# A change to a kernel

A Trainium2 kernel in raw Bass. Each change is traced through the code before it is run; then its result is given, and at the end why.

## The inputs

From the reference program:

~~~python
kernel_name = 'mk_adaln_d1_jaxref_r8_71baa8'
_drawn_inputs = setup_inputs
def setup_inputs(seed: int=0):
    np.random.seed(seed)
    _w = jnp.asarray
    def _L0_attn_setup():
        import jax, jax.numpy as jnp
        import numpy as np
        HIDDEN = 256
        KEY = 256
        EPS = 1e-05
        key = jax.random.key(seed)
        k1, k2, k3 = jax.random.split(key, 3)
        B, S = (4, 256)
        x = jax.random.normal(k1, (B, S, HIDDEN), dtype=jnp.float32)
        bq = 1.0 / np.sqrt(HIDDEN)
        qkv = jax.random.uniform(k2, (HIDDEN, KEY * 3), minval=-bq, maxval=bq, dtype=jnp.float32)
        bo = 1.0 / np.sqrt(KEY)
        o_proj = jax.random.uniform(k3, (KEY, HIDDEN), minval=-bo, maxval=bo, dtype=jnp.float32)
        gamma = jnp.ones((HIDDEN,), dtype=jnp.float32)
        beta = jnp.zeros((HIDDEN,), dtype=jnp.float32)
        return {'x': x, 'qkv': qkv, 'o_proj': o_proj, 'gamma': gamma, 'beta': beta}
    _L0_attn_in = _L0_attn_setup()
    def _L0_ffn_setup():
        import jax, jax.numpy as jnp
        import numpy as np
        TOP_K = 4
        key = jax.random.key(seed)
        ks = jax.random.split(key, 8)
        B, S, D, E, H, HS = (2, 256, 256, 16, 128, 512)
        scaled = lambda k, shape, fan: jax.random.normal(k, shape, jnp.float32) * fan ** (-0.5)
        return {'x': jax.random.normal(ks[0], (B, S, D), jnp.float32), 'w_router': scaled(ks[1], (D, E), D), 'we1': scaled(ks[2], (E, D, H), D), 'we3': scaled(ks[3], (E, D, H), D), 'we2': scaled(ks[4], (E, H, D), H), 'ws1': scaled(ks[5], (D, HS), D), 'ws3': scaled(ks[6], (D, HS), D), 'ws2': scaled(ks[7], (HS, D), HS)}
    _L0_ffn_in = _L0_ffn_setup()
    _L0_c = _w((lambda *s: np.random.randn(*s).astype(np.float32) * 0.05)(2, 256))
    _L0_wmod = _w((lambda *s: np.random.randn(*s).astype(np.float32) * 0.05)(256, 6 * 256) * 256 ** (-0.5))
    _d = {'L0_attn_x': _L0_attn_in['x'], 'L0_attn_qkv': _L0_attn_in['qkv'], 'L0_attn_o_proj': _L0_attn_in['o_proj'], 'L0_attn_gamma': _L0_attn_in['gamma'], 'L0_attn_beta': _L0_attn_in['beta'], 'L0_ffn_w_router': _L0_ffn_in['w_router'], 'L0_ffn_we1': _L0_ffn_in['we1'], 'L0_ffn_we3': _L0_ffn_in['we3'], 'L0_ffn_we2': _L0_ffn_in['we2'], 'L0_ffn_ws1': _L0_ffn_in['ws1'], 'L0_ffn_ws3': _L0_ffn_in['ws3'], 'L0_ffn_ws2': _L0_ffn_in['ws2'], 'L0_c': _L0_c, 'L0_wmod': _L0_wmod}
    _x0 = _d['L0_attn_x']
    _d['L0_attn_x'] = jax.random.normal(jax.random.fold_in(jax.random.key(seed), 1), (2, 1024, 256), dtype=_x0.dtype)
    del _x0
    return _d
def setup_inputs(seed=0):
    import zlib
    import numpy as np
    out = dict(_drawn_inputs(seed))
    spreads = {'L0_attn_gamma': (1.0, 0.6), 'L0_attn_beta': (0.0, 0.8)}
    factors = {'L0_attn_qkv': 5.127,
     'L0_attn_o_proj': 5.288,
     'L0_ffn_w_router': 3.585,
     'L0_ffn_we1': 3.366,
     'L0_ffn_we3': 3.273,
     'L0_ffn_we2': 3.227,
     'L0_ffn_ws1': 7.321,
     'L0_ffn_ws3': 6.899,
     'L0_ffn_ws2': 6.845}
    for name, (base, spread) in spreads.items():
        noise = np.random.default_rng([zlib.crc32(name.encode()), seed]).standard_normal(out[name].shape)
        drawn = base * np.exp(spread * noise) if base else spread * noise
        out[name] = jnp.asarray(drawn.astype(out[name].dtype))
    for name, factor in factors.items():
        out[name] = (out[name] * factor).astype(out[name].dtype)
    return out
~~~

## The kernel

This version passes the check below. Parts that the changes do not touch are left out, as marked.

~~~python
from contextlib import ExitStack
import concourse.bass as bass
from concourse import mybir
F32 = mybir.dt.float32
F32R = mybir.dt.float32r
I32 = mybir.dt.int32
U32 = mybir.dt.uint32
ALU = mybir.AluOpType
ACT = mybir.ActivationFunctionType
AX = mybir.AxisListType
PE_ENGINE, SP_ENGINE, DVE_ENGINE = mybir.EngineType.PE, mybir.EngineType.SP, mybir.EngineType.DVE
P = 128
D = 256
DC = D // P
B, S = 2, 1024
T = B * S
NT = S // P
TILES = B * NT
# ... lines 19 to 26 left out
BT = TB // P
# ... lines 28 to 37 left out
FIRST = -5
LAST = TILES
KEY_SLOTS = NT + 2
# ... lines 41 to 49 left out
LOAD_OF = {e: n for n, (first, end) in enumerate(LOADS) for e in range(first, end)}
# ... lines 51 to 64 left out
def slot_of(t):
    return t if t < KEY_SLOTS else t - KEY_SLOTS
def key_runs(first, end):
    runs = []
    for t in range(first, end):
        if runs and slot_of(t) == runs[-1][1] + runs[-1][2]:
            runs[-1][2] += 1
        else:
            runs.append([t - first, slot_of(t), 1])
    return runs
def units_of(t):
    row, i = divmod(t, NT)
    first = row * UNITS + (i if i < BT else BT + 2 * (i - BT))
    return [(first + n // BT, n, min(BT, i + 1 - n)) for n in range(0, i + 1, BT)]
UNITS = BT + 2 * (NT - BT)
PT_RING = 3
def tile_of_unit(u):
    row, v = divmod(u, UNITS)
    return row * NT + (v if v < BT else BT + (v - BT) // 2)
NG = TILES // BT
# ... lines 85 to 94 left out
POWERS = {}
for _group in (g for s in range(FIRST, LAST + 2) for g in norms_of(s)):
    _count = len(set(POWERS.values())) + 1
    for _norm in _group:
        POWERS[_norm] = _count
# ... lines 100 to 106 stand in the diff
    ctx = ExitStack()
    with ctx:
        def sem(name):
            return ctx.enter_context(nc.semaphore(name))
        ORIGIN = (nc.sbuf_base + 31) // 32 * 32
# ... lines 112 to 114 left out
        def at(name, where, shape, dt=F32):
# ... lines 116 to 134 left out
        xn = at("xn", A + 8192, [P, 2, D])
        xf = at("xf", A + 8704, [P, 2, DC, P])
# ... lines 137 to 172 left out
        xs_own = [at(f"xs_own{n}", where, [P, ROW]) for n, where in enumerate(
# ... lines 174 to 176 left out
        y_in = [at(f"y_in{k}", where, [P, TILES, D]) for k, where in enumerate(
# ... lines 178 to 180 left out
        ident = sb("ident", [P, P])
# ... lines 182 to 188 left out
        earlier = sb("earlier", [P, P])
# ... lines 190 to 193 left out
        h2f = sb("h2f", [P, 2, DC, P])
# ... lines 195 to 230 left out
        places = sb("places", [1, 2 * NTL + NTL], I32)
        assert ORIGIN + 4 * free[0] <= nc.sbuf_usable_end, (ORIGIN + 4 * free[0], nc.sbuf_usable_end)
        def r_part(at_, n):
            return rpool[:, at_:at_ + n]
        KS = KEY_SLOTS * P
# ... lines 236 to 243 stand in the diff
        pT_lo = r_part(12800, 1536).rearrange("p (u k) -> p u k", k=BANK)
        wqk_hi = r_part(14336, 512).rearrange("p (c d) -> p c d", c=DC)
# ... lines 246 to 259 stand in the diff
            return ps[:, 2 * (t % 2):2 * (t % 2) + 2, :].rearrange("p b n -> p (b n)")[:, 0:(t % NT + 1) * P]
        def pv_out(t):
            if t == TILES - 1:
                return ps[:, Y1, 0:D]
            return ps[:, 2 * (t % 2) + 1, 0:D]
        LG_AT, RANK_AT, COUNT_AT = D, D + 4 * E, D + 8 * E
        def pv_side(t, at_, n):
            bank = Y1 if t == TILES - 1 else 2 * (t % 2) + 1
# ... lines 268 to 284 left out
        s_wqk_hi, s_wqk_lo, s_wvo_hi, s_wvo_lo = (sem(n) for n in ("wqk_hi", "wqk_lo", "wvo_hi", "wvo_lo"))
        tl = {n: sem("t_" + n) for n in (
            "bn1", "stat1", "u", "h", "bn2", "stat2", "xlo", "negmax", "vqlo", "ptlo", "rinv", "x1", "bn3", "stat3",
            "hlo",
            "shift2", "shift3", "rmul", "resid", "z2", "h2row", "lg",
            "xT", "vq", "scores", "pT", "h2T", "pv",
            "xn", "xf", "xhi", "exp", "vqhi", "pthi", "h2f", "hhi")}
        s_veps, s_rstd = sem("variance_eps"), sem("inverse_std")
        s_q, s_qhi, s_qlo = (sem(n) for n in ("query_mm", "query_hi", "query_lo"))
        def inverted(eng, n, t):
            eng.wait_ge(s_rstd, POWERS[n, t])
        def done(eng, stage_, t):
            if t >= 0:
                eng.wait_ge(tl[stage_], t + 1)
        s_rt, s_shifted, s_rexp, s_lg_mm, s_rank_read = (sem(n) for n in (
            "router_chain", "shifted", "router_exp", "last_logits_mm", "rank_read"))
# ... lines 301 to 311 left out
        s_rxT, s_rxhi, s_rxlo, s_rgu, s_rsilu, s_rg, s_rgT, s_rghi, s_rglo, s_rdown, s_ry = (sem("r_" + n) for n in (
            "xT", "xhi", "xlo", "gate_up", "silu", "g", "gT", "ghi", "glo", "down", "y"))
# ... lines 314 to 318 left out
        def load_routed(eng, first, end, sem_):
            for c in range(DC):
                rows = slice(c * P, (c + 1) * P)
# ... lines 322 to 338 left out
        def _(sp):
            with nc.allow_non_contiguous_dma(reason="small column loads"):
                sp.dma_start(cols[:, 2:2 + B, :], c_in.rearrange("b (c p) -> p b c", p=P)).then_inc(s_ld_c, 16)
            def token_tile(t):
                done(sp, "resid", t - 4)
                sp.dma_start(x_in[:, t % 4, :], x_t[t // NT, t % NT]).then_inc(s_x[t % 4], 16)
# ... lines 345 to 433 left out
        def _(pool):
            nc.gpsimd.memset(eps[:], EPS).then_inc(s_eps, 1)
            nc.gpsimd.memset(ident[:], 1.0).then_inc(s_const, 1)
# ... lines 437 to 478 left out
            def mean_shift(n, t):
                j = place_of(n, t)
                inverted(pool, n, t)
                nc.gpsimd.tensor_scalar(shift[:, n - 1, t % 4:t % 4 + 1], mv[:, n - 1, j, 0:1],
                                        rstd[:, n - 1, j:j + 1], -1.0, ALU.mult, ALU.mult
                                        ).then_inc(tl[f"shift{n}"], 1)
            def residual(t):
                done(pool, "h", t)
                if t % NT == 0:
                    pool.wait_ge(s_ga, t // NT + 1)
                nc.gpsimd.tensor_tensor(x1[:, t, :], h[:, t % 2, :], mod_a[:, t // NT, 2 * D:3 * D], ALU.mult
                                        ).then_inc(tl["rmul"], 1)
                done(pool, "rmul", t)
                nc.gpsimd.tensor_tensor(x1[:, t, :], x1[:, t, :], x_in[:, t % 4, :], ALU.add
                                        ).then_inc(tl["resid"], 1)
# ... lines 494 to 536 left out
        def _(act):
# ... lines 538 to 542 left out
            def load_table(func):
                act.wait_ge(s_eps, 1)
                if tables[0]:
                    act.wait_ge(s_table, tables[0])
                nc.scalar.activation(table_out[:], eps[:], func).then_inc(s_table, 1)
                tables[0] += 1
# ... lines 549 to 551 left out
            nc.scalar.activation(silu_c[:], cols[:, 2:4, :], ACT.Silu).then_inc(s_siluc, 1)
# ... lines 553 to 556 left out
            nc.scalar.activation(ident_r[:], ident[:], ACT.Copy).then_inc(s_constr, 1)
            nc.scalar.activation(mask_r[:], mask_raw[:], ACT.Copy).then_inc(s_constr, 1)
            act.wait_ge(s_wt_mm, 1)
            nc.scalar.activation(wT_sb[:, 0, :, :], ps[:, 6, :].rearrange("p (k c) -> p k c", k=DC), ACT.Copy
                                 ).then_inc(s_wt_a, 1)
            act.wait_ge(s_wt_mm, 3)
            nc.scalar.activation(wT_sb[:, 2, :, :], ps[:, 5, :].rearrange("p (k c) -> p k c", k=DC), ACT.Copy
                                 ).then_inc(s_wt_a, 1)
            act.wait_ge(s_wqk_mm, 1)
            nc.scalar.activation(wqk_hi, ps[:, 6, :].rearrange("p (c d) -> p c d", c=DC), ACT.Copy,
                                 scale=D ** -0.5).then_inc(s_wqk_hi, 1)
            def wvo_copy():
                act.wait_ge(s_wvo_mm, 1)
                nc.scalar.activation(wT_sb[:, 2, :, :], ps[:, 7, :].rearrange("p (c d) -> p c d", c=DC), ACT.Copy
                                     ).then_inc(s_wvo_raw, 1)
            def wvo_split(b):
                act.wait_ge(s_wvf, b + 1)
                nc.scalar.activation(wvo_hi[:, b, :, :], wT_sb[:, b, :, :], ACT.Copy).then_inc(s_wvo_hi, 1)
            def gate_a_copy():
                act.wait_ge(s_ga_mm, 2)
                nc.scalar.activation(mod_a[:, 1, 2 * D:3 * D], ps[:, 3, 0:D], ACT.Copy).then_inc(s_ga_raw, 1)
            def gate_b_copy():
                act.wait_ge(s_gb_mm, 2)
                nc.scalar.activation(gate_b[:], ps[:, 5, :].rearrange("p (b d) -> p b d", b=B), ACT.Copy
                                     ).then_inc(s_gb_raw, 1)
            def split_shared(e):
                act.wait_ge(s_ld_s, 5 * 16)
                act.wait_ge(s_wvo_lo, B)
                nc.scalar.activation(w_hi_s[:, e, 0:W2], w_raw_s[:, e, 0:W2], ACT.Copy).then_inc(s_whi_s, 1)
            def split_routed(e):
                act.wait_ge(s_ld_w[LOAD_OF[e]], 5 * 16)
                done(act, "pv", TILES - 1)
                nc.scalar.activation(w_hi_r[:, e, :], w_raw_r[:, e, :], ACT.Copy).then_inc(s_whi_r, 1)
            def silu_step(n):
                bank, whole = unit(n)
                act.wait_ge(s_ab, n + 1)
                if n < 2:
                    done(act, "vq", TILES - 1)
                elif n != UNITS_FIRST:
                    act.wait_ge(s_y, before_unit(n) + 1)
                if n == UNITS_FIRST + 1:
                    act.wait_ge(s_shared, UNITS_FIRST // SH)
                nc.scalar.activation(whole, ps[:, bank, :], ACT.Silu).then_inc(s_silu, 1)
            def router_exp(g):
                act.wait_ge(s_shifted, g + 1)
                nc.scalar.activation(cw[:], cw[:], ACT.Exp).then_inc(s_rexp, 1)
            def norm2(t):
                j = place_of(3, t)
                done(act, "shift3", t)
                if t == TILES - 1:
                    act.wait_ge(s_regions, 16 * 5)
                nc.scalar.activation(hrow[:, t, 0:D], x1[:, t, :], ACT.Identity, scale=rstd[:, 2, j:j + 1],
                                     bias=shift[:, 2, t % 4:t % 4 + 1]).then_inc(tl["z2"], 1)
            def norm2_cols(t):
                done(act, "h2T", t)
                done(act, "hlo", t - 2)
                if t == 0:
                    act.wait_ge(s_cols, 1)
                for c in range(DC):
                    last = nc.scalar.activation(h2f[:, t % 2, c, :], ps[:, Y0, c * P:(c + 1) * P], ACT.Identity,
                                                scale=mod_cols[:, t // NT, 1, c:c + 1],
                                                bias=mod_cols[:, t // NT, 0, c:c + 1])
                last.then_inc(tl["h2f"], 1)
            def norm2_hi(t):
                b, j = divmod(t, BT)
                done(act, "h2f", t)
                nc.scalar.activation(h2T_hi[:, b, :, j * P:(j + 1) * P], h2f[:, t % 2, :, :], ACT.Copy
                                     ).then_inc(tl["hhi"], 1)
            def norm2_rows(t):
                done(act, "h2T", t + 1)
                nc.scalar.activation(hrow[:, t, 0:D], ps[:, Y0, D:2 * D], ACT.Copy).then_inc(tl["h2row"], 1)
            def norm1_rows(t):
                done(act, "shift2", t)
                done(act, "xT", t - 2)
# ... lines 631 to 665 stand in the diff
                    if t == 0:
                        act.wait_ge(s_ld_cols, 32)
                    done(act, "xlo", t - 2)
                    for c in range(DC):
                        last = nc.scalar.activation(xf[:, t % 2, c, :], ps[:, Y0, c * P:(c + 1) * P], ACT.Identity,
                                                    scale=cols[:, 0, c:c + 1], bias=cols[:, 1, c:c + 1])
                    last.then_inc(tl["xf"], 1)
                    done(act, "xf", t)
                    if t >= KEY_SLOTS:
# ... lines 675 to 680 stand in the diff
                    if t >= 2:
                        done(act, "pT", units_of(t - 2)[-1][0])
                    done(act, "rinv", t - 4)
                    nc.scalar.activation(probs[:, t % 2, 0:(t % NT + 1) * P], score_banks(t), ACT.Exp,
                                         bias=negmax[:, t % 4:t % 4 + 1],
# ... lines 686 to 704 stand in the diff
                    norm1_rows(s + 3)
                if s == -2:
                    wvo_split(0)
                    load_table(ACT.Exp)
                if s == 5:
                    wvo_split(1)
                if s - 1 in RANKED_AT and s < LAST:
                    router_exp(RANKED_AT.index(s - 1))
                if 12 <= s < 12 + SH:
                    split_shared(s - 12)
            norm2(TILES - 2)
            norm2_cols(TILES - 3)
            norm2_rows(TILES - 4)
            silu_step(1)
            norm2(TILES - 1)
            norm2_cols(TILES - 2)
            norm2_rows(TILES - 3)
            norm2_hi(TILES - 3)
            norm2_hi(TILES - 2)
            splits = {3: [0, 1], 4: [2, 3], 5: [4, 5], 6: [6, 7], 7: [8, 9], 8: [10, 11], 9: [12], 10: [13, 14], 11: [15]}
            for n in range(2, UNITS_FIRST):
                silu_step(n)
                if n == 2:
                    norm2_cols(TILES - 1)
                    norm2_rows(TILES - 2)
                    norm2_hi(TILES - 1)
                if n == 3:
                    norm2_rows(TILES - 1)
                if n == 2:
                    router_exp(NG - 1)
                    load_table(ACT.Silu)
                for e in splits.get(n, []):
                    split_routed(e)
            def x_hi(n):
                act.wait_ge(s_rxT, n + 1)
                nc.scalar.activation(xT_hi[:, n % 2].rearrange("p i c t -> p (i c t)"), ps[:, 6 + n % 2, :], ACT.Copy
                                     ).then_inc(s_rxhi, 1)
            def g_rows_hi(n):
                act.wait_ge(s_rgT, n + 1)
                nc.scalar.activation(gT_hi[:, n % 2].rearrange("p i t -> p (i t)"), ps[:, 2 + n % 2, 0:2 * P],
                                     ACT.Copy).then_inc(s_rghi, 1)
            def silu_rows(n):
                act.wait_ge(s_rgu, n + 1)
                nc.scalar.activation(r_silu[:, n % 2], ps[:, n % 2, :].rearrange("p (i w) -> p i w", i=2)[:, :, 0:H],
                                     ACT.Silu).then_inc(s_rsilu, 1)
            def y_rows(n):
# ... lines 751 to 754 left out
                nc.scalar.activation(y_sb[:, r].rearrange("p i d -> p (i d)"), ps[:, 4 + n % 2, :], ACT.Copy
                                     ).then_inc(s_ry, 1)
            silu_step(UNITS_FIRST)
# ... lines 758 to 769 left out
            for n in range(UNITS_FIRST + 1, UNITS_SH):
                silu_step(n)
        @block.vector
        def _(dve):
# ... lines 774 to 818 left out
            def wqk_split():
                dve.wait_ge(s_wqk_hi, 1)
                nc.vector.scalar_tensor_tensor(out=wqk_lo, in0=ps[:, 6, :].rearrange("p (c d) -> p c d", c=DC),
                                               scalar=D ** -0.5, in1=wqk_hi.bitcast(F32), op0=ALU.mult,
                                               op1=ALU.subtract).then_inc(s_wqk_lo, 1)
            def wvo_gate(b):
                dve.wait_ge(s_wvo_raw, 1)
                dve.wait_ge(s_ga, b + 1)
                for c in range(DC):
                    last = nc.vector.tensor_tensor(wT_sb[:, b, c, :], wT_sb[:, 2, c, :], mod_a[:, b, 2 * D:3 * D],
                                                   ALU.mult)
                last.then_inc(s_wvf, 1)
            def wvo_split(b):
                dve.wait_ge(s_wvo_hi, b + 1)
                nc.vector.tensor_tensor(wvo_lo[:, b, :, :], wT_sb[:, b, :, :], wvo_hi[:, b, :, :].bitcast(F32),
                                        ALU.subtract).then_inc(s_wvo_lo, 1)
# ... lines 835 to 845 left out
            def stats(n, src, t):
                done(dve, f"stat{n}", t - 4)
                nc.vector.bn_stats(bn[:, n - 1, place_of(n, t), :], src).then_inc(tl[f"bn{n}"], 1)
            def stats_end(n, t, read_by):
# ... lines 850 to 852 left out
                    inverted(dve, n, t - 4)
                nc.vector.bn_aggr(mv[:, n - 1, place_of(n, t), :], bn[:, n - 1, place_of(n, t), :]).then_inc(tl[f"stat{n}"], 1)
            def x_lo(t):
                at = slot_of(t) * P
                done(dve, "xhi", t)
# ... lines 858 to 874 stand in the diff
                tok = slice(j * P, (j + 1) * P)
                nc.vector.tensor_tensor(h2T_lo[:, b, :, tok], h2f[:, t % 2, :, :],
                                        h2T_hi[:, b, :, tok].bitcast(F32), ALU.subtract).then_inc(tl["hlo"], 1)
            chain = [0]
            def link(ins):
# ... lines 880 to 886 left out
            def logits(t):
                if t < TILES - 3:
                    done(dve, "pv", t + 3)
                    src = pv_side(t + 3, LG_AT, E)
                else:
                    dve.wait_ge(s_lg_mm, t - (TILES - 3) + 1)
                    src = ps[:, Y1, LG_AT + (t - (TILES - 4)) * E:LG_AT + (t - (TILES - 4) + 1) * E]
                nc.vector.tensor_copy(lg[:, t // BT % 2, t % BT, :], src).then_inc(tl["lg"], 1)
            def route_choose(g):
# ... lines 896 to 902 left out
                nc.vector.tensor_tensor(cw[:], mine, top8[:, :, 0:1].broadcast_to(full), ALU.subtract
# ... lines 904 to 927 left out
            def rank_read(g):
                dve.wait_ge(s_rank_mm, g + 1)
                if g < NG - 1:
                    done(dve, "pv", RANKED_AT[g])
                src = ps[:, Y1, RANK_AT:RANK_AT + BT * E] if g == NG - 1 else pv_side(RANKED_AT[g], RANK_AT, BT * E)
# ... lines 933 to 935 left out
            def route_slots(g):
                tiles = slice(g * BT, (g + 1) * BT)
                def end_of(m, i):
                    return m[:, tiles, D:ROW].rearrange("p t (e two) -> p t e two", two=2)[:, :, :, i]
# ... lines 940 to 961 left out
            def route_places():
                count, tiles_of, upto, from_, past, own, a1, a2 = (tb[:, n, :] for n in range(8))
                dve.wait_ge(s_rank_mm, NG)
                dve.wait_ge(s_slots, NG)
# ... lines 966 to 1001 left out
                nc.vector.tensor_tensor(tv[:, 8:9], tv[:, 3:4], tv[:, 4:5], ALU.subtract).then_inc(s_tv, 1)
# ... lines 1003 to 1028 left out
            def split_shared(e):
                dve.wait_ge(s_whi_s, e + 1)
                nc.vector.tensor_tensor(w_lo_s[:, e, 0:W2], w_raw_s[:, e, 0:W2], w_hi_s[:, e, 0:W2].bitcast(F32),
                                        ALU.subtract).then_inc(s_wlo_s, 1)
            def split_routed(e):
                dve.wait_ge(s_whi_r, e + 1)
                nc.vector.tensor_tensor(w_lo_r[:, e, :], w_raw_r[:, e, :], w_hi_r[:, e, :].bitcast(F32),
                                        ALU.subtract).then_inc(s_wlo_r, 1)
# ... lines 1037 to 1090 left out
            def residual_scaled(t):
                done(dve, "resid", t - 1)
                nc.vector.tensor_tensor(x1[:, t, :], h[:, t % 2, :], mod_a[:, t // NT, 2 * D:3 * D], ALU.mult
                                        ).then_inc(tl["rmul"], 1)
            def residual_added(t):
                done(dve, "rmul", t)
                nc.vector.tensor_tensor(x1[:, t, :], x1[:, t, :], x_in[:, t % 4, :], ALU.add
                                        ).then_inc(tl["resid"], 1)
# ... lines 1099 to 1101 left out
            def norm1_centred(c):
                done(dve, "stat1", c)
                done(dve, "resid", c - 2)
                done(dve, "xn", c - 2)
                if c % NT == 0:
                    dve.wait_ge(s_mod1, 2 * (c // NT + 1))
                nc.vector.scalar_tensor_tensor(out=h[:, c % 2, :], in0=x_in[:, c % 4, :],
                                               scalar=mv[:, 0, c % 4, 0:1], in1=mod_a[:, c // NT, D:2 * D],
                                               op0=ALU.subtract, op1=ALU.mult).then_inc(tl["u"], 1)
            def norm1_scaled(c):
                inverted(dve, 1, c)
                done(dve, "u", c)
                nc.vector.scalar_tensor_tensor(out=h[:, c % 2, :], in0=h[:, c % 2, :],
                                               scalar=rstd[:, 0, c % 4:c % 4 + 1], in1=mod_a[:, c // NT, 0:D],
                                               op0=ALU.mult, op1=ALU.add).then_inc(tl["h"], 1)
# ... lines 1117 to 1137 left out
            x_lo(0)
# ... lines 1139 to 1142 left out
            x_lo(1)
# ... lines 1144 to 1148 left out
            norm1_centred(3)
            stats1(4)
            norm1_scaled(3)
            stats_end(1, 4, "u")
            stats2(3)
# ... lines 1154 to 1159 stand in the diff
                        done(dve, "pthi", u)
                        nc.vector.tensor_tensor(pT_lo[:, u % PT_RING, 0:n * P], ps[:, X0 + u % 2, 0:n * P],
                                                pT_hi[:, u % PT_RING, 0:n * P].bitcast(F32), ALU.subtract
                                                ).then_inc(tl["ptlo"], 1)
                t = s
                if 0 <= t < TILES:
                    done(dve, "scores", t)
                    done(dve, "exp", t - 4)
                    nc.vector.tensor_reduce(negmax[:, t % 4:t % 4 + 1], score_banks(t), AX.X, ALU.max,
                                            negate=True).then_inc(tl["negmax"], 1)
                if s == LAST:
                    g_step(0)
                a, c = s + 5, s + 4
                if a < TILES:
                    stats1(a)
                if c < TILES:
# ... lines 1176 to 1182 stand in the diff
                t = s - 1
                if 0 <= t < TILES:
                    done(dve, "exp", t)
                    done(dve, "x1", t - 4)
                    nc.vector.reciprocal(rinv[:, t % 4:t % 4 + 1], rowsum[:, t % 4:t % 4 + 1]
                                         ).then_inc(tl["rinv"], 1)
# ... lines 1189 to 1193 left out
                if 0 <= t < TILES:
# ... lines 1195 to 1200 left out
                    done(dve, "pv", t)
                    nc.vector.scalar_tensor_tensor(out=x1[:, t, :], in0=pv_out(t),
                                                   scalar=rinv[:, t % 4:t % 4 + 1], in1=x1[:, t, :],
                                                   op0=ALU.mult, op1=ALU.add).then_inc(tl["x1"], 1)
# ... lines 1205 to 1242 left out
            route_choose(NG - 1)
            route_count(NG - 1)
            g_step(3)
            rank_read(NG - 1)
            route_slots(NG - 1)
            norm2_lo(TILES - 1)
            splits = {4: [0, 1, 2], 5: [3, 4], 6: [5, 6], 7: [7, 8, 9], 8: [10, 11], 9: [12], 10: [13, 14], 11: [15]}
            for n in range(SH, UNITS_FIRST):
# ... lines 1251 to 1259 left out
                for e in splits.get(n, []):
# ... lines 1261 to 1331 left out
        def _(pe):
            def split3(dst, w, x_, first, last):
                nc.tensor.matmul(dst, w[0], x_[0], start=first, stop=False)
                nc.tensor.matmul(dst, w[0], x_[1], start=False, stop=False)
                return nc.tensor.matmul(dst, w[1], x_[0], start=False, stop=last)
# ... lines 1337 to 1390 left out
            def transpose_back(t):
                if t < TILES:
                    done(pe, "z2", t)
                    done(pe, "xf", min(t + 5, TILES - 1))
                done(pe, "h2f", t - 1)
                done(pe, "h2row", t - 2)
                if t < TILES:
                    for c in range(DC):
                        last = nc.tensor.transpose(ps[:, Y0, c * P:(c + 1) * P], hrow[:, t, c * P:(c + 1) * P],
                                                   ident[:])
                if t > 0:
                    for c in range(DC):
                        last = nc.tensor.transpose(ps[:, Y0, D + c * P:D + (c + 1) * P], h2f[:, (t - 1) % 2, c, :],
                                                   ident[:])
                last.then_inc(tl["h2T"], 1)
            def logits(t, to):
                done(pe, "h2f", t)
                if t == 0:
                    pe.wait_ge(s_ld_wr, 16)
                for c in range(DC):
                    last = nc.tensor.matmul(to, h2f[:, t % 2, c, :], wr[:, c, :], start=(c == 0), stop=(c == DC - 1))
# ... lines 1412 to 1425 left out
            def tile_places():
                pe.wait_ge(s_carry, NG)
                nc.tensor.matmul(ps[:, Y1, COUNT_AT:COUNT_AT + E], ones[:], carry[:, NG % 2, :], start=True, stop=True)
            def tile_values():
                pe.wait_ge(s_tv, 1)
                for n, what in enumerate((5, 7, 6, 8, 2)):
                    last = nc.tensor.matmul(ps[:, Y0, n * NTL:(n + 1) * NTL], tv[:, what:what + 1].broadcast_to((P, P)),
                                            ident[:, 0:NTL], start=True, stop=True)
                last.then_inc(s_places_mm, 1)
            def gate_up(n):
# ... lines 1436 to 1439 left out
                elif n == 1:
                    done(pe, "exp", TILES - 1)
                first = unit(n)[0]
                for bank, to in ((first, w1_at), (first + 1, w3_at)):
                    if n == 0 and to is w3_at:
                        done(pe, "x1", TILES - 2)
                    for c in range(DC):
                        cols_ = slice(to(c), to(c) + H)
                        last = split3(ps[:, bank, :], (w_hi_s[:, e, cols_], w_lo_s[:, e, cols_]),
                                      (h2T_hi[:, b, c, :], h2T_lo[:, b, c, :]), c == 0, c == DC - 1)
                last.then_inc(s_ab, 1)
            def down(n, tiles=range(BT)):
                b, e = divmod(n, SH)
                pe.wait_ge(s_g, n + 1)
                for j in tiles:
# ... lines 1455 to 1457 left out
                    tok = slice(j * P, (j + 1) * P)
                    last = nc.tensor.matmul(to, unit(n)[1][:, tok], w_raw_s[:, e, W2:WX],
                                            start=(e == 0 and b < NB - 1 and j % 2 == 0), stop=(e == SH - 1),
                                            skip_group_check=True)
                if BT - 1 in tiles or n == UNITS_SH - 1:
                    last.then_inc(s_y, 1)
            def place_sum(k, first):
                pe.wait_ge(s_yin[max(k, 1) - 1][NB - 1], 32 if k < 2 else 16)
                for j in range(BT):
# ... lines 1467 to 1472 stand in the diff
                    gate_a()
                if s == 0:
                    gate_b(0)
                    gate_b(1)
                t = s - 1
                if 0 <= t < TILES:
# ... lines 1479 to 1481 left out
                        pe.wait_ge(s_gb_raw, 1)
                    done(pe, "exp", t)
                    for u, first, n in units_of(t):
                        done(pe, "ptlo", u - 2)
                        for j in range(n):
# ... lines 1487 to 1498 stand in the diff
                        pe.wait_ge(s_mod1, 2)
                    if t == 1:
                        pe.wait_ge(s_ga, 1)
                    row0, i = t // NT * NT, t % NT
                    for first in range(0, i + 1, BT):
                        end = min(first + BT, i + 1)
                        dst = ps[:, 2 * (t % 2) + first // BT, :]
                        own = end == i + 1
                        if first > 0:
                            done(pe, "x1", t - 2)
                        for off, slot, n in key_runs(row0 + first, row0 + end):
                            masked = own and first + off + n == end
# ... lines 1511 to 1539 stand in the diff
                        pe.wait_ge(s_wvo_lo, t // NT + 1)
                    tok = slice(slot_of(t) * P, (slot_of(t) + 1) * P)
                    def values(bank):
                        for c in range(DC):
                            last = split3(ps[:, bank, 0:D], (xnT_hi[:, c, tok], xnT_lo[:, c, tok]),
                                          (wvo_hi[:, t // NT, c, :], wvo_lo[:, t // NT, c, :]), c == 0, c == DC - 1)
                        return last
                    def queries():
                        for m in range(DC):
                            for c in range(DC):
                                last = split3(ps[:, Y1, D + m * P:D + (m + 1) * P],
                                              (wqk_hi[:, c, m * P:(m + 1) * P], wqk_lo[:, c, m * P:(m + 1) * P]),
                                              (xnT_hi[:, c, tok], xnT_lo[:, c, tok]), c == 0, c == DC - 1)
                        return last
                    if t in QUERY_FIRST:
# ... lines 1555 to 1558 left out
                        values(QUERY_FIRST[t]).then_inc(tl["vq"], 1)
                    else:
                        values(Y1)
                        queries().then_inc(tl["vq"], 1)
                if s == LAST:
# ... lines 1564 to 1566 left out
                if 0 <= t < TILES:
                    done(pe, "x1", t - 2)
                    if t == 0:
                        pe.wait_ge(s_mod1, 4)
                    if t == 1:
                        pe.wait_ge(s_ga_raw, 1)
                    if t in RANKED_AT:
# ... lines 1574 to 1579 stand in the diff
                        for j in range(n):
                            slot = slot_of(row0 + first + j)
                            last = split3(pv_out(t),
                                          [m[:, u % PT_RING, j * P:(j + 1) * P] for m in (pT_hi, pT_lo)],
                                          [m[:, slot, :] for m in (v_hi, v_lo)],
                                          first + j == 0, first + j == i)
                    last.then_inc(tl["pv"], 1)
                if 0 <= s - 3 and s < LAST:
                    transpose_back(s - 3)
                if s == LAST - 1:
                    done(pe, "exp", TILES - 2)
                    gate_up(0)
            def last_logits(t):
                done(pe, "x1", TILES - 1)
                done(pe, "lg", t - 1)
                logits(t, ps[:, Y1, LG_AT + (t - (TILES - 4)) * E:LG_AT + (t - (TILES - 4) + 1) * E]
# ... lines 1596 to 1599 left out
            for n in range(2, UNITS_FIRST):
# ... lines 1601 to 1608 left out
                if n == 4:
                    done(pe, "lg", TILES - 1)
                    tile_places()
                    rank(NG - 1, ps[:, Y1, RANK_AT:RANK_AT + BT * E])
                if n == 7:
                    done(pe, "h2row", TILES - 1)
# ... lines 1615 to 1627 left out
            def rows_back(n):
# ... lines 1629 to 1631 left out
                for i in tiles_of(n):
                    for c in range(DC):
                        last = nc.tensor.transpose(ps[:, 6 + n % 2, (i * DC + c) * P:(i * DC + c + 1) * P],
                                                   rows_of(n)[i][:, c * P:(c + 1) * P], ident[:])
                last.then_inc(s_rxT, 1)
            def rows_gate_up(n, of):
# ... lines 1638 to 1643 left out
                for i in tiles_of(n):
                    for c in range(DC):
                        last = split3(ps[:, n % 2, i * D:(i + 1) * D],
# ... lines 1647 to 1650 left out
            def g_back(n):
# ... lines 1652 to 1654 left out
                for i in tiles_of(n):
                    last = nc.tensor.transpose(ps[:, 2 + n % 2, i * P:(i + 1) * P], r_g[:, n % 2, i, :], ident[:])
# ... lines 1657 to 1721 left out
~~~

## The check

Each version is built for the chip and then run in the instruction-level simulator with its race detector on. The run must end, and the outputs must be finite and agree with the reference within bounds. A version can fail by a data race, a semaphore race, a deadlock, NaN or inf, wrong values, a read of memory that it has not written, or a refusal by the build. The simulator fills memory that was never written with NaN and refuses most reads of bytes that still belong to an earlier tile.

## Change 1, to the kernel above

~~~diff
--- before.py
+++ after.py
@@ -100,7 +100,9 @@
 def place_of(n, t):
     return (t + n - 1) % 4
 UNITS_FIRST = 12
+EARLY = 3
 QUERY_FIRST = {1: 3, 2: 3, 3: 1}
+SINGLE = 4
 def adaln_block(nc, x, qkv, o_proj, gamma, beta, w_router, we1, we3, we2, ws1, ws3, ws2, c_in, wmod, out):
     xg = nc.dram_tensor("xg_rows", (XG_ROWS, ROW), F32, kind="Internal").ap()
     yb = nc.dram_tensor("y_rows", (Y_ROWS, D), F32, kind="Internal").ap()
@@ -236,8 +238,8 @@
         V_HI, Q_HI, V_LO, Q_LO = 0, KEY_SLOTS * D, KEY_SLOTS * D + 2 * D, 2 * KEY_SLOTS * D + 2 * D
         v_hi = r_part(V_HI, KEY_SLOTS * D).rearrange("p (t d) -> p t d", d=D)
         v_lo = r_part(V_LO, KEY_SLOTS * D).rearrange("p (t d) -> p t d", d=D)
-        qT_hi = r_part(Q_HI, 2 * D).rearrange("p (s c t) -> p s c t", s=2, c=DC)
-        qT_lo = r_part(Q_LO, 2 * D).rearrange("p (s c t) -> p s c t", s=2, c=DC)
+        qT_hi = r_part(Q_HI, 2 * D).rearrange("p (c s t) -> p c s t", s=2, c=DC)
+        qT_lo = r_part(Q_LO, 2 * D).rearrange("p (c s t) -> p c s t", s=2, c=DC)
         xnT_hi = r_part(6144, DC * KS).rearrange("p (c t) -> p c t", c=DC)
         xnT_lo = r_part(8704, DC * KS).rearrange("p (c t) -> p c t", c=DC)
         pT_hi = r_part(11264, 1536).rearrange("p (u k) -> p u k", k=BANK)
@@ -246,14 +248,17 @@
         wqk_lo = r_part(14848, 512).rearrange("p (c d) -> p c d", c=DC)
         wvo_hi = r_part(15360, 1024).rearrange("p (b c d) -> p b c d", b=B, c=DC)
         wvo_lo = r_part(16384, 1024).rearrange("p (b c d) -> p b c d", b=B, c=DC)
-        def vq(v0, q0, t):
-            at = v0 + slot_of(t) * D
-            apart = q0 + t % 2 * D - at
-            return r_part(at, 2 * apart).rearrange("p (two x) -> p two x", two=2)[:, :, 0:D]
+        def pair_of(v0, q0, n):
+            return r_part(q0, 2 * D) if n % 2 == 0 else r_part(v0 + slot_of(n - 1) * D, 2 * D)
+        def keys_at(n):
+            at = slot_of(n) * P
+            return slice(at, at + 2 * P)
         def v_of(v0, t):
             return r_part(v0 + slot_of(t) * D, D)
         def q_of(q0, t):
-            return r_part(q0 + t % 2 * D, D)
+            return r_part(q0, 2 * D).rearrange("p (c s t) -> p c s t", s=2, c=DC)[:, :, t % 2, :]
+        def y1_queries():
+            return ps[:, Y1, D:2 * D].rearrange("p (c t) -> p c t", c=DC)
         ps = ctx.enter_context(nc.psum_tensor("ps", [P, 8, BANK], F32))
         X0, Y0, Y1, TR = 4, 6, 7, 6
         def score_banks(t):
@@ -631,35 +636,7 @@
                 nc.scalar.activation(xn[:, t % 2, :], h[:, t % 2, :], ACT.Identity,
                                      scale=rstd[:, 1, place_of(2, t):place_of(2, t) + 1], bias=shift[:, 1, t % 4:t % 4 + 1]
                                      ).then_inc(tl["xn"], 1)
-            for s in range(FIRST, LAST + 1):
-                if s == -2:
-                    wvo_copy()
-                if s == 1:
-                    gate_b_copy()
-                if 0 <= s - 4:
-                    norm2_cols(s - 4)
-                if s == LAST:
-                    norm2(s - 3)
-                    norm2_rows(s - 5)
-                t = s - 1
-                if 0 <= t < TILES:
-                    for u, first, n in units_of(t):
-                        done(act, "pT", u)
-                        if u >= PT_RING:
-                            done(act, "pv", tile_of_unit(u - PT_RING))
-                        nc.scalar.activation(pT_hi[:, u % PT_RING, 0:n * P], ps[:, X0 + u % 2, 0:n * P],
-                                             ACT.Copy).then_inc(tl["pthi"], 1)
-                if s == LAST:
-                    router_exp(NG - 2)
-                    load_table(ACT.Silu)
-                    silu_step(0)
-                if 0 <= s - 5 and s < LAST:
-                    norm2_rows(s - 5)
-                if 0 <= s - 3 and s < LAST:
-                    norm2(s - 3)
-                if 0 <= s - 4:
-                    norm2_hi(s - 4)
-                t = s + 2
+            def columns(t):
                 if 0 <= t < TILES:
                     at = slot_of(t) * P
                     done(act, "xT", t)
@@ -675,6 +652,38 @@
                         done(act, "scores", NT - 1)
                     nc.scalar.activation(xnT_hi[:, :, at:at + P], xf[:, t % 2, :, :], ACT.Copy
                                          ).then_inc(tl["xhi"], 1)
+            for s in range(FIRST, LAST + 1):
+                if s == -2:
+                    wvo_copy()
+                if s == 1:
+                    gate_b_copy()
+                if 0 <= s - 4:
+                    norm2_cols(s - 4)
+                if s == LAST:
+                    norm2(s - 3)
+                    norm2_rows(s - 5)
+                if 0 <= s - 5 and s < LAST:
+                    norm2_rows(s - 5)
+                if EARLY <= s:
+                    columns(s + 2)
+                t = s - 1
+                if 0 <= t < TILES:
+                    for u, first, n in units_of(t):
+                        done(act, "pT", u)
+                        if u >= PT_RING:
+                            done(act, "pv", tile_of_unit(u - PT_RING))
+                        nc.scalar.activation(pT_hi[:, u % PT_RING, 0:n * P], ps[:, X0 + u % 2, 0:n * P],
+                                             ACT.Copy).then_inc(tl["pthi"], 1)
+                if s == LAST:
+                    router_exp(NG - 2)
+                    load_table(ACT.Silu)
+                    silu_step(0)
+                if 0 <= s - 3 and s < LAST:
+                    norm2(s - 3)
+                if 0 <= s - 4:
+                    norm2_hi(s - 4)
+                if s < EARLY:
+                    columns(s + 2)
                 t = s
                 if 0 <= t < TILES:
                     done(act, "negmax", t)
@@ -686,19 +695,22 @@
                                          accum_out=rowsum[:, t % 4:t % 4 + 1]).then_inc(tl["exp"], 1)
                 t = s + 1
                 if 0 <= t < TILES:
-                    if t in QUERY_FIRST:
+                    if t == 0:
+                        done(act, "vq", 0)
+                        nc.scalar.activation(q_of(Q_HI, 0), y1_queries(), ACT.Copy).then_inc(s_qhi, 1)
+                        nc.scalar.activation(v_of(V_HI, 0), ps[:, Y1, 0:D], ACT.Copy).then_inc(tl["vqhi"], 1)
+                    elif t < SINGLE:
                         act.wait_ge(s_q, t)
                         done(act, "scores", t - 2)
-                        nc.scalar.activation(q_of(Q_HI, t), ps[:, Y1, D:2 * D], ACT.Copy).then_inc(s_qhi, 1)
-                    done(act, "vq", t)
-                    done(act, "scores", t - 2)
-                    if t >= KEY_SLOTS:
-                        done(act, "pv", NT - 1)
-                    if t in QUERY_FIRST:
+                        nc.scalar.activation(q_of(Q_HI, t), y1_queries(), ACT.Copy).then_inc(s_qhi, 1)
+                        done(act, "vq", t)
                         nc.scalar.activation(v_of(V_HI, t), ps[:, QUERY_FIRST[t], 0:D], ACT.Copy).then_inc(tl["vqhi"], 1)
                     else:
-                        nc.scalar.activation(vq(V_HI, Q_HI, t), ps[:, Y1, :].rearrange("p (two x) -> p two x", two=2),
-                                             ACT.Copy).then_inc(tl["vqhi"], 1)
+                        done(act, "vq", t)
+                        done(act, "scores", t - 1)
+                        if t > KEY_SLOTS:
+                            done(act, "pv", NT - 1)
+                        nc.scalar.activation(pair_of(V_HI, Q_HI, t), ps[:, Y1, :], ACT.Copy).then_inc(tl["vqhi"], 1)
                 if s == -1:
                     gate_a_copy()
                 if 0 <= s + 3 < TILES:
@@ -858,17 +870,17 @@
                 nc.vector.tensor_tensor(xnT_lo[:, :, at:at + P], xf[:, t % 2, :, :],
                                         xnT_hi[:, :, at:at + P].bitcast(F32), ALU.subtract).then_inc(tl["xlo"], 1)
             def vq_lo(t):
-                if t in QUERY_FIRST:
-                    dve.wait_ge(s_qhi, t)
-                    nc.vector.tensor_tensor(q_of(Q_LO, t), ps[:, Y1, D:2 * D], q_of(Q_HI, t).bitcast(F32),
+                if t < SINGLE:
+                    dve.wait_ge(s_qhi, t + 1)
+                    nc.vector.tensor_tensor(q_of(Q_LO, t), y1_queries(), q_of(Q_HI, t).bitcast(F32),
                                             ALU.subtract).then_inc(s_qlo, 1)
                     done(dve, "vqhi", t)
-                    nc.vector.tensor_tensor(v_of(V_LO, t), ps[:, QUERY_FIRST[t], 0:D], v_of(V_HI, t).bitcast(F32),
-                                            ALU.subtract).then_inc(tl["vqlo"], 1)
+                    nc.vector.tensor_tensor(v_of(V_LO, t), ps[:, QUERY_FIRST.get(t, Y1), 0:D],
+                                            v_of(V_HI, t).bitcast(F32), ALU.subtract).then_inc(tl["vqlo"], 1)
                     return
                 done(dve, "vqhi", t)
-                nc.vector.tensor_tensor(vq(V_LO, Q_LO, t), ps[:, Y1, :].rearrange("p (two x) -> p two x", two=2),
-                                        vq(V_HI, Q_HI, t).bitcast(F32), ALU.subtract).then_inc(tl["vqlo"], 1)
+                nc.vector.tensor_tensor(pair_of(V_LO, Q_LO, t), ps[:, Y1, :], pair_of(V_HI, Q_HI, t).bitcast(F32),
+                                        ALU.subtract).then_inc(tl["vqlo"], 1)
             def norm2_lo(t):
                 b, j = divmod(t, BT)
                 done(dve, "hhi", t)
@@ -1154,6 +1166,8 @@
             stats_end(2, 3, "shift2")
             modulation2()
             for s in range(0, LAST + 1):
+                if EARLY <= s and s + 2 < TILES:
+                    x_lo(s + 2)
                 t = s - 1
                 if 0 <= t < TILES:
                     for u, first, n in units_of(t):
@@ -1176,7 +1190,7 @@
                     norm1_centred(c)
                 if a < TILES:
                     stats_end(1, a, "u")
-                if s + 2 < TILES:
+                if s < EARLY:
                     x_lo(s + 2)
                 if c < TILES:
                     norm1_scaled(c)
@@ -1467,6 +1481,37 @@
                     nc.tensor.matmul(ps[:, 4 + j // 2, j % 2 * D:(j % 2 + 1) * D], ident[:],
                                      y_in[k][:, (NB - 1) * BT + j, :], start=(first and j % 2 == 0), stop=False,
                                      skip_group_check=True)
+            def columns(t):
+                if 0 <= t < TILES:
+                    done(pe, "xn", t)
+                    done(pe, "xf", t - 1)
+                    done(pe, "h2f", t - 6)
+                    done(pe, "h2row", t - 7)
+                    if t == 0:
+                        pe.wait_ge(s_wqk_lo, 1)
+                    for c in range(DC):
+                        last = nc.tensor.transpose(ps[:, Y0, c * P:(c + 1) * P], xn[:, t % 2, c * P:(c + 1) * P],
+                                                   ident[:])
+                    last.then_inc(tl["xT"], 1)
+            def queries_of_two(n):
+                done(pe, "xlo", n + 1)
+                done(pe, "vqlo", n - 1)
+                for m in range(DC):
+                    for c in range(DC):
+                        last = split3(ps[:, Y1, m * D:(m + 1) * D],
+                                      (wqk_hi[:, c, m * P:(m + 1) * P], wqk_lo[:, c, m * P:(m + 1) * P]),
+                                      (xnT_hi[:, c, keys_at(n)], xnT_lo[:, c, keys_at(n)]), c == 0, c == DC - 1)
+                last.then_inc(tl["vq"], 1)
+            def values_of_two(n):
+                done(pe, "vqlo", n - 1)
+                if (n - 1) % NT == 0:
+                    pe.wait_ge(s_wvo_lo, n // NT + 1)
+                for i, t in enumerate((n - 1, n)):
+                    tok = slice(slot_of(t) * P, (slot_of(t) + 1) * P)
+                    for c in range(DC):
+                        last = split3(ps[:, Y1, i * D:(i + 1) * D], (xnT_hi[:, c, tok], xnT_lo[:, c, tok]),
+                                      (wvo_hi[:, t // NT, c, :], wvo_lo[:, t // NT, c, :]), c == 0, c == DC - 1)
+                last.then_inc(tl["vq"], 1)
             for s in range(FIRST, LAST + 1):
                 if s == -1:
                     modulation1()
@@ -1487,12 +1532,14 @@
                             last = nc.tensor.transpose(ps[:, X0 + u % 2, j * P:(j + 1) * P],
                                                        probs[:, t % 2, (first + j) * P:(first + j + 1) * P], ident[:])
                         last.then_inc(tl["pT"], 1)
+                if EARLY <= s:
+                    columns(s + 2)
                 t = s
                 if 0 <= t < TILES:
-                    if t in QUERY_FIRST:
-                        pe.wait_ge(s_qlo, t)
+                    if t < SINGLE:
+                        pe.wait_ge(s_qlo, t + 1)
                     else:
-                        done(pe, "vqlo", t)
+                        done(pe, "vqlo", t - t % 2)
                     done(pe, "exp", t - 2)
                     if t == 0:
                         pe.wait_ge(s_constr, 2)
@@ -1511,29 +1558,24 @@
                             keys = slice(slot * P, (slot + n) * P)
                             for c in range(DC):
                                 last = split3(dst[:, off * P:(off + n) * P],
-                                              (qT_hi[:, t % 2, c, :], qT_lo[:, t % 2, c, :]),
+                                              (qT_hi[:, c, t % 2, :], qT_lo[:, c, t % 2, :]),
                                               (xnT_hi[:, c, keys], xnT_lo[:, c, keys]), c == 0,
                                               c == DC - 1 and not masked)
                         if own:
                             last = nc.tensor.matmul(dst[:, (i - first) * P:(i - first + 1) * P], ident_r[:],
                                                     mask_r[:], start=False, stop=True)
                     last.then_inc(tl["scores"], 1)
-                t = s + 2
-                if 0 <= t < TILES:
-                    done(pe, "xn", t)
-                    done(pe, "xf", t - 1)
-                    done(pe, "h2f", t - 6)
-                    done(pe, "h2row", t - 7)
-                    if t == 0:
-                        pe.wait_ge(s_wqk_lo, 1)
-                    for c in range(DC):
-                        last = nc.tensor.transpose(ps[:, Y0, c * P:(c + 1) * P], xn[:, t % 2, c * P:(c + 1) * P],
-                                                   ident[:])
-                    last.then_inc(tl["xT"], 1)
+                if s < EARLY:
+                    columns(s + 2)
                 if s == -1:
                     modulation2()
                 t = s + 1
-                if 0 <= t < TILES:
+                if SINGLE <= t < TILES:
+                    if t % 2 == 0:
+                        queries_of_two(t)
+                    else:
+                        values_of_two(t)
+                if 0 <= t < SINGLE:
                     done(pe, "xlo", t)
                     done(pe, "vqlo", t - 1)
                     if t % NT == 0:
@@ -1574,6 +1616,8 @@
                         rank(RANKED_AT.index(t), pv_side(t, RANK_AT, BT * E))
                     if t >= 3:
                         logits(t - 3, pv_side(t, LG_AT, E))
+                    if t >= SINGLE:
+                        done(pe, "vqlo", t - t % 2 + 1)
                     row0, i = t // NT * NT, t % NT
                     for u, first, n in units_of(t):
                         done(pe, "ptlo", u)
~~~

### Trace

1. Hunks in order.
- `EARLY = 3` and `SINGLE = 4` are added.
- `qT_hi`/`qT_lo` change from (s c t) to (c s t).
- `vq` becomes `pair_of`, with `keys_at`, a strided `q_of` and `y1_queries`.
- ACT: a `columns` function runs before `pT_hi` from s=3, and `norm2_rows` moves up. The query/value copies split for t<4 and pair for t>=4.
- DVE: `vq_lo` follows the same split, and `x_lo(s + 2)` moves to the head of the step.
- PE: `columns`, `queries_of_two` and `values_of_two` are added. The waits of scores and pv on `vqlo`/`s_qlo` change.

2. Layout. `KEY_SLOTS` is 10, so V_HI=0, Q_HI=2560, V_LO=3072 and Q_LO=5632, ending at 6144 where `xnT_hi` begins. Paired queries write `ps[:, Y1, m * D:(m + 1) * D]`, 256 tokens per chunk m. Bank offset m*256 + s*128 + t equals the (c s t) offset in `r_part(q0, 2 * D)`. The single form maps `[:, :, t % 2, :]` to `y1_queries()` as [P, 2, 128]. Scores read `qT_hi[:, c, t % 2, :]`, which matches.

3. Slots of pairs. n=4 gives keys 512:768. n=8 gives slots 8,9 and n=10 gives slots 0,1. n=14 gives slots 4,5. Values n=5 write slots 4,5, n=9 writes 8,9 and n=11 writes 0,1. No pair crosses the wrap. `wvo_hi[:, t // NT]` is row 1 for tiles 8 and 9, and `n // NT + 1` = 2 at n=9 is the right wait.

4. Counts. `vq`, `vqhi` and `vqlo` still rise by one per t, since t even signals queries and t odd signals values. `s_qhi` now also counts t=0, and both waits use t+1. `s_q` is still raised by t=1,2,3 only, and ACT waits `s_q` >= t there. Tile 0 waits `vq` 1 instead. The counts agree.

5. Does an overwrite of Q meet a late reader? `queries_of_two(6)` is copied by ACT after `done(act, "scores", t - 1)`, scores(5), the last reader of the pair 4,5. Tile 4 waits scores(3). PE issues scores(s) before the pair of step s, so no cycle forms. DVE's Q_LO write follows `vqhi`, so it inherits the order.

6. Does an overwrite of V meet a late reader? The first reused slot is written at t=11, and `if t > KEY_SLOTS` makes ACT wait pv(7), issued at PE step 8. Tile 10 writes queries only. This closes.

7. Are V values ready for pv? pv(4) waits `vqlo` up to tile 5, raised after `values_of_two(5)` at step 4, while pv(4) is at step 5. pv(3) relies on `queries_of_two(4)`, which already waited vqlo(3) at step 3. pv(14) at step 15 waits vqlo(15), which also protects Y1 before the logits written there at step 16.

8. Does the early `columns` deadlock? At PE step s it waits xf(s+1), h2f(s-4) and h2row(s-5). On ACT, `norm2_cols(s - 4)` and the moved `norm2_rows(s - 5)` both come before `columns(s + 2)`. They need h2T(s-4), from PE step s-1. ACT's `columns` waits xT(s+2), behind the pT transposes of tile s-1. Those wait ptlo u-2, and with at most two units per tile (BT taken as 4) that is always an earlier tile's unit, so ACT's `pthi` for this tile is not needed. At s=8, tile 10 waits scores(7), already issued. No cycle appears.

9. DVE's moved `x_lo(s + 2)` waits xhi(s+2), which needs nothing from DVE's step s. At s=3 `queries_of_two(4)` needs xlo(5), supplied by that head call. For s<3 the old place supplies tiles 2 to 4. The last is s=13, tile 15.

10. Bank Y1 writes. `queries_of_two` and `values_of_two` both wait `vqlo`, n-1, so both readers of the previous contents have finished. The single t=3 has its values in bank 1. scores(4) uses bank 1 only after PE has passed vqlo(3). Y0 stays ordered by xf, h2f and h2row.

11. Readers of Y1 among themselves. In the paired form ACT reads the whole bank once, and DVE waits `vqhi`. For t=1,2,3 ACT reads Y1 for queries, raises `s_qhi`, then reads bank 3, 3 or 1 for values. DVE's Y1 read therefore has that bank alone.

12. Tile 0 differs. ACT issues `q_of(Q_HI, 0), y1_queries()` with inc `s_qhi`, then at once `v_of(V_HI, 0), ps[:, Y1, 0:D]` with inc `vqhi`. DVE in `vq_lo(0)` does `dve.wait_ge(s_qhi, t + 1)`, value 1, then reads `y1_queries()`, which is `ps[:, Y1, D:2 * D]`. Does anything order DVE's read against ACT's second read? `done(dve, "vqhi", t)` comes only after the query subtraction, and ACT waits for nothing between its two copies. Nothing orders them. Both touch bank 7 on all four quadrants, in disjoint columns.

13. The Trainium skill's PSUM page says that two different engines on one bank and quadrant at once raise a collision, ScalarE read against VectorE read included, also for disjoint columns. The removed form of tile 0 had a single ACT read with DVE behind `vqhi`, so the overlap is new. Whether DVE arrives while the second copy runs depends on timing: the 256-column ACT read starts right as DVE is released. Whether the race detector counts two reads is not shown.

14. Operands. ACT and DVE read PSUM and write SBUF, with one PSUM input per DVE instruction. The matmuls of `queries_of_two` and `values_of_two` are 256 columns wide within one bank. No refusal is visible.

15. Weighing. Layout, counts, slot reuse and step order hold. The one access without an order is tile 0's pair of reads of bank Y1: ACT's value copy against DVE's query subtraction. It would be met early, before the first scores. The forecast is a bank conflict there, with doubt over read-against-read detection.

Verdict before the run: it fails with a data race (chance of passing: 42 in 100).

### Result

The version failed with a data race.

~~~text
PsumBankConflict: PSUM bank conflict (core 0): DVE READ(ps) and the earlier Activation READ(ps) both use PSUM bank 7, partitions 0-31, and nothing orders them: the earlier instruction is Activation instruction #24 and engine DVE is only synchronized with Activation instructions through #23.
Prior Instruction I-1881 : ACT Activation out=[dt.float32r@rpool_67_set:[[17408, 128], [1, 256]]] in=[dt.float32@ps_set+3584:[[4096, 128], [1, 256]], 0, 1, 0] func=ActivationFunctionType.Copy  update:S[t_vqhi]++1
Current Instruction I-2920 : DVE TensorTensor wait:S[query_hi]>=1 out=[dt.float32r@rpool_67_set+5632:[[17408, 128], [256, 2], [1, 128]]] in=[dt.float32@ps_set+3840:[[4096, 128], [1, 256]], dt.float32@rpool_67_set+2560:[[17408, 128], [256, 2], [1, 128]]] op=AluOpType.subtract  update:S[query_lo]++1
~~~

## Trying a fix

Step 12 found this: Activation #24 (I-1881, `t_vqhi`) is the value copy, and I-2920 is DVE's query subtraction, released by `query_hi>=1`, bank 7. For tile 0 DVE must first wait `vqhi`; tiles 1 to 3 keep values in another bank.

~~~diff
--- before.py
+++ after.py
@@ -872,4 +872,6 @@
             def vq_lo(t):
                 if t < SINGLE:
+                    if t == 0:
+                        done(dve, "vqhi", t)
                     dve.wait_ge(s_qhi, t + 1)
                     nc.vector.tensor_tensor(q_of(Q_LO, t), y1_queries(), q_of(Q_HI, t).bitcast(F32),
~~~

DVE's first read of Y1 for tile 0 now follows both ACT copies. ACT raises `vqhi` for tile 0 after waiting only for `vq`, so the added wait closes no cycle, and no count moves. The remaining risk is a later fault hidden by this early stop: the strided `q_of` beside scores, or an order in left-out lines. The printed waits appear to hold. Chance of passing: 77 in 100.

The patched version passed the check.

The run confirms that the wait on `vqhi` closes the conflict of tile 0 and that no further fault stops the check; the patched version was not run on a chip. The patch cures the fault: it gives up only the overlap of ACT's value copy with DVE's query subtraction at tile 0. Tiles 1 to 3 keep their overlap. The wait on `s_qhi` stays for tile 0, though `vqhi` makes it redundant there.

## Why change 1 failed

The message and the Trainium skill's PSUM page give the rule: two engines in one bank and quadrant at the same time collide, reads against reads and disjoint columns included. Before the change tile 0 was not in `QUERY_FIRST`, so one ACT instruction read the whole bank and DVE waited for `vqhi` first. On a chip, reads that overlap in time would raise error 1004 and mostly return wrong data.

The trace in hindsight. The forecast of the trace was right. Step 12 decided it, and step 13 supplied the rule; its doubt whether the detector counts two reads is settled: it does.

Step 8 takes BT as 4. The printed `QUERY_FIRST`, the bank width of 512 and `PT_RING` fit that; `BT = TB // P` is printed, but the line that sets `TB` is left out. The pass of the patched version supports the closures of steps 5 to 10 in the simulator only. The trace named no second fault, and the run of the patched version showed none.

To carry over. When one engine's access to a PSUM bank is split into two instructions and the other engine's wait is attached to the first, check that the second engine cannot touch the same bank and quadrant while the later access is outstanding, even where both only read and the columns are disjoint.
